# A change to a kernel

A Trainium2 kernel in Tile for eight cores. Each change is traced through the code before it is run; then its result is given, and at the end why.

## The inputs

From the reference program:

~~~python
kernel_name = 'mk_adj_ffn_d1_adj_r2_a5049e'
~~~

The reference program's inputs, by name, type and shape, before any split over the cores:

~~~text
x: bfloat16 [10000, 128]
adj: bfloat16 [10000, 10000]
L0_gnn_item_feat: bfloat16 [10000, 128]
L0_gnn_W_item: bfloat16 [128, 128]
L0_gnn_b_item: bfloat16 [128]
L0_gnn_W_user: bfloat16 [128, 128]
L0_gnn_b_user: bfloat16 [128]
L0_ffn_gate_w: bfloat16 [128, 8]
L0_ffn_gate_b: bfloat16 [8]
L0_ffn_W1: bfloat16 [8, 128, 256]
L0_ffn_b1: bfloat16 [8, 256]
L0_ffn_W2: bfloat16 [8, 256, 128]
L0_ffn_b2: bfloat16 [8, 128]
~~~

## The kernel

This version passes the check below.

~~~python
from concourse import bass, mybir
from concourse.kernels.custom_comms.operand import get_peer_info
from concourse.libnrt import ArmIdentity, PhysicalAddress
BF = mybir.dt.bfloat16
F32 = mybir.dt.float32
U32 = mybir.dt.uint32
ALU = mybir.AluOpType
ACT = mybir.ActivationFunctionType
ET = mybir.EngineType
NBLK = 10
ROWS = 1250
QC = 2500
NB = 40
FS = 320
FO = 32
NCH = 4
CB = NB // NCH
RANKS = list(range(8))
GROUPS = [(0, 4), (4, 7), (7, 9), (9, 10)]
PHYS = {ArmIdentity(k, n=128).logical: k for k in range(128)}
def route(logical):
    return get_peer_info(PhysicalAddress.from_phys(PHYS[logical]), PhysicalAddress.from_phys(PHYS[logical - logical % 8]))
def input_shard_spec():
    ax = ("core_a", "core_b", "hbm")
    return {"x": (ax, None), "adj": (ax, None)}
def kernel(tc, ins, outs):
    nc = tc.nc
    adj, x, feat = ins["adj"], ins["x"], ins["L0_gnn_item_feat"]
    out = outs[0]
    with (
        tc.sbuf_pool(name="const", bufs=1) as cp,
        tc.sbuf_pool(name="tr", bufs=2) as tp,
        tc.sbuf_pool(name="work", bufs=3) as wp,
        tc.sbuf_pool(name="work2", bufs=2) as wp2,
        tc.psum_pool(name="pagg", bufs=2) as pagg,
        tc.psum_pool(name="pmisc", bufs=1) as pm,
        tc.psum_pool(name="ph", bufs=2) as ph,
    ):
        nat = [cp.tile([128, 4, 4, 640], BF, name=f"nat{i}") for i in range(3)]
        F = cp.tile([128, NB, FS], BF, name="F")
        xs = cp.tile([128, NBLK, 128], BF, name="xs")
        w1 = cp.tile([128, 8, 256], BF, name="w1")
        w2 = cp.tile([128, 8, 2, 128], BF, name="w2")
        every = [cp.tile([128, 8, b - a, 128], BF, name=f"every{a}") for a, b in GROUPS]
        def ob(blk):
            i, (a, _) = next((i, g) for i, g in enumerate(GROUPS) if g[0] <= blk < g[1])
            return every[i][:, 0, blk - a, :]
        xnT = cp.tile([128, NBLK, 128], BF, name="xnT")
        mv1 = cp.tile([128, NBLK, 2], F32, name="mv1")
        rs1 = cp.tile([128, NBLK], F32, name="rs1")
        b1 = cp.tile([128, 2, 8], F32, name="b1")
        sa = [cp.tile([128, 131], BF, name=f"sa{i}") for i in range(2)]
        cwp = [cp.tile([128, 128], BF, name=f"cwp{i}") for i in range(2)]
        ys = [pm.tile([128, 4, 128], F32, name=f"y{i}") for i in range(2)]
        y = lambda e: ys[e % 2][:, e // 2 % 4, :]
        bank = lambda name: pm.tile([128, 512], F32, name=name)
        W = lambda name, shape, dt=F32: wp.tile(shape, dt, name=name)
        def load_adj(blk, ch):
            n = nat[blk % 3]
            c0 = ch * CB * 64
            w = min(CB * 64, QC - c0)
            for g in range(4):
                col = g * QC + c0
                if blk < 9:
                    nc.sync.dma_start(
                        out=n[g * 32:g * 32 + 32, ch, :, :w],
                        in_=adj[:1152, col:col + w].rearrange("(r j b) c -> b j r c", j=32, b=9)[blk])
                else:
                    base = adj[1152:, col:col + w]
                    nc.sync.dma_start(
                        out=n[g * 32:g * 32 + 26, ch, :, :w],
                        in_=bass.AP(base.tensor, base.offset, [[10000, 26], [24 * 10000, 4], [1, w]]))
            if blk == 3:
                nc.sync.dma_start(out=w2[:, 2 * ch:2 * ch + 2],
                                  in_=ins["L0_ffn_W2"][2 * ch:2 * ch + 2].rearrange("e (p k) d -> p e k d", k=2))
        def load_feat(ch):
            b0 = ch * CB
            b1_ = min(b0 + CB, NB - 1)
            for g in range(4):
                src = feat[g * QC:(g + 1) * QC, :]
                nc.sync.dma_start(
                    out=F[g * 32:g * 32 + 32, b0:b1_, FO:FO + 256],
                    in_=src[b0 * 64:b1_ * 64, :].rearrange("(b i q) c -> i b (q c)", i=32, q=2))
                if ch == NCH - 1:
                    nc.sync.dma_start(
                        out=F[g * 32:g * 32 + 2, NB - 1, FO:FO + 256],
                        in_=src[39 * 64:, :].rearrange("(i q) c -> i (q c)", q=2))
        def small(name, shape, src):
            t = cp.tile(shape, BF, name=name)
            nc.gpsimd.dma_start(out=t[:], in_=src)
            return t
        Ts, Ps = {}, {}
        def transpose_unit(blk, ch):
            if ch == 0:
                Ts[blk] = tp.tile([128, NB, 4, 32], U32, name="T")
            n = nat[blk % 3][:].bitcast(U32)
            nc.vector.transpose(
                out=Ts[blk][:, ch * CB:(ch + 1) * CB].rearrange("p b r j -> p r b j"),
                in_=n[:, ch, :, :].rearrange("p r (b i) -> p r b i", i=32))
        def stream_unit(blk, b0, n_):
            if b0 == 0:
                Ps[blk] = pagg.tile([128, 512], F32, name="P")
            Tb = Ts[blk][:].rearrange("p b r j -> p b (r j)").bitcast(BF).rearrange("p b (u q) -> p b u q", q=2)
            for b in range(b0, b0 + n_):
                for q in range(2):
                    nc.tensor.matmul(
                        Ps[blk][:, q:q + 129], lhsT=Tb[:, b, :, q], rhs=F[:, b, FO - 1 + q * 129:FO - 1 + q * 129 + 129],
                        start=(b == 0 and q == 0), stop=(b == NB - 1 and q == 1), skip_group_check=True)
        prologue = tc.manual_schedule(engines={ET.PE, ET.DVE, ET.Activation, ET.Pool, ET.SP})
        prologue.__enter__()
        nc.vector.memset(F[:, NB - 1, :], 0.0)
        nc.vector.memset(F[:, :, FO - 1:FO], 1.0)
        nc.vector.memset(F[:, :, FO + 256:FO + 257], 1.0)
        warm = cp.tile([1, 8], F32, name="warm")
        nc.vector.memset(warm[:], 0.0)
        nc.scalar.activation(out=warm[:], in_=warm[:], func=ACT.Gelu)
        wi_n = cp.tile([128, 128], BF, name="wi_n")
        wu_n = cp.tile([128, 128], BF, name="wu_n")
        for ch in range(NCH):
            load_adj(0, ch)
            load_feat(ch)
            if ch == 0:
                nc.sync.dma_start(out=xs[:, :9, :], in_=x[:1152, :].rearrange("(p b) c -> p b c", b=9))
            if ch == 1:
                nc.sync.dma_start(out=wi_n[:], in_=ins["L0_gnn_W_item"][:, :])
                nc.sync.dma_start(out=wu_n[:], in_=ins["L0_gnn_W_user"][:, :])
        ones = cp.tile([128, 128], F32, name="ones")
        nc.vector.memset(ones[:], 1.0)
        nc.vector.memset(xs[:, 9, :], 0.0)
        wi_p = cp.tile([128, 2, 128], BF, name="wi_p")
        nc.vector.memset(wi_p[:], 0.0)
        gb8 = cp.tile([128, 8], BF, name="gb8")
        nc.vector.memset(gb8[:], 0.0)
        b2 = cp.tile([128, 128], BF, name="b2")
        nc.vector.memset(b2[:], 0.0)
        b1n = cp.tile([128, 256], BF, name="b1n")
        nc.vector.memset(b1n[:], 0.0)
        mhalf = cp.tile([128, NBLK], F32, name="mhalf")
        nc.vector.memset(mhalf[:], -0.5)
        nc.gpsimd.memset(nat[0][:, 3, :, QC - 1920:], 0.0)
        ident = cp.tile([128, 128], F32, name="ident")
        nc.gpsimd.affine_select(out=ident[:], in_=ones[:], pattern=[[-1, 128]], base=0,
                                channel_multiplier=1, compare_op=ALU.is_equal, fill=0.0)
        identb = cp.tile([128, 128], BF, name="identb")
        nc.scalar.copy(out=identb[:], in_=ident[:])
        row = lambda e: identb[:, e:e + 1].broadcast_to([128, 128])
        for r in range(4):
            nc.gpsimd.dma_start(out=xs[r * 32:r * 32 + 26, 9, :], in_=x[1152 + r * 24:1152 + r * 24 + 26, :])
        nc.gpsimd.dma_start(out=b1n[0:8, :], in_=ins["L0_ffn_b1"][:, :])
        nc.gpsimd.dma_start(out=wi_p[:, 0, 0:1], in_=ins["L0_gnn_b_item"][:, None])
        nc.gpsimd.dma_start(out=wi_p[:, 1, 126:127], in_=ins["L0_gnn_b_item"][:, None])
        nc.gpsimd.dma_start(out=wi_p[:, 1, 127:128], in_=ins["L0_gnn_b_user"][:, None])
        nc.gpsimd.dma_start(out=gb8[0:1, :], in_=ins["L0_ffn_gate_b"][None, :])
        gw_b = small("gw_b", [128, 8], ins["L0_ffn_gate_w"][:, :])
        nc.gpsimd.dma_start(out=b2[0:8, :], in_=ins["L0_ffn_b2"][:, :])
        for t in sa:
            nc.gpsimd.memset(t[:, 130:131], 1.0)
        for t in cwp:
            nc.gpsimd.memset(t[:], 0.0)
        for i in (1, 2):
            nc.gpsimd.memset(nat[i][:, 3, :, QC - 1920:], 0.0)
        wiT = cp.tile([128, 2, 128], BF, name="wiT")
        wuT = cp.tile([128, 128], BF, name="wuT")
        gw = cp.tile([128, 8], F32, name="gw")
        iota = cp.tile([128, 8], F32, name="iota")
        for ch in range(NCH):
            load_adj(1, ch)
        for ch in range(NCH):
            load_adj(2, ch)
            nc.sync.dma_start(out=w1[:, 2 * ch:2 * ch + 2], in_=ins["L0_ffn_W1"][2 * ch:2 * ch + 2].rearrange("e d h -> d e h"))
        def ln_stats(b0, b1_):
            for blk in range(b0, b1_):
                st = wp.tile([128, 6], F32, name="st1")
                nc.vector.bn_stats(out=st[:], in_=xs[:, blk, :])
                nc.vector.bn_aggr(out=mv1[:, blk, :], in_=st[:])
        def ln_x():
            for blk in range(NBLK):
                nc.vector.tensor_scalar(out=ob(blk), in0=xs[:, blk, :], scalar1=mv1[:, blk, 0:1],
                                        scalar2=rs1[:, blk:blk + 1], op0=ALU.subtract, op1=ALU.mult)
        def ln_xT(b0, b1_):
            ptb = bank("C")[:].bitcast(BF)
            for blk in range(b0, b1_):
                nc.tensor.transpose(ptb[:, (blk - b0) * 128:(blk - b0 + 1) * 128], ob(blk), identb[:])
            nc.scalar.copy(out=xnT[:, b0:b1_, :], in_=ptb[:, :(b1_ - b0) * 128])
        def setup_weights():
            ptb = bank("A")[:].bitcast(BF)
            nc.scalar.copy(out=wi_p[:, 0, 1:128], in_=wi_n[:, 0:127])
            nc.scalar.copy(out=wi_p[:, 1, 125:126], in_=wi_n[:, 127:128])
            for k in range(2):
                nc.tensor.transpose(ptb[:, k * 128:k * 128 + 128], wi_p[:, k, :], identb[:])
            nc.tensor.transpose(ptb[:, 256:384], wu_n[:], identb[:])
            for k in range(2):
                nc.tensor.transpose(ptb[:, 384 + 128 * k:512 + 128 * k], b1nv[:, k, :], identb[:])
            nc.scalar.copy(out=wiT[:].rearrange("p k c -> p (k c)"), in_=ptb[:, 0:256])
            nc.scalar.copy(out=wuT[:], in_=ptb[:, 256:384])
            nc.scalar.copy(out=b1[:], in_=ptb[:, 384:640].rearrange("p (k e) -> p k e", k=2)[:, :, 0:8])
            nc.scalar.mul(out=gb8[:], in_=gb8[:], mul=0.5)
            nc.scalar.mul(out=gw[:], in_=gw_b[:], mul=0.5)
        def rstd_x():
            nc.gpsimd.tensor_scalar(out=rs1[:], in0=mv1[:, :, 1], scalar1=1e-5, scalar2=None, op0=ALU.add)
            nc.gpsimd.tensor_tensor(out=rs1[:], in0=rs1[:], in1=mhalf[:], op=ALU.pow)
            for e in range(8):
                nc.gpsimd.memset(iota[:, e:e + 1], float(e))
        def prologue_step(g):
            if g == 0:
                ln_x()
            if g == 2:
                setup_weights()
            if g in (5, 6, 7):
                ln_xT((g - 5) * 4, min((g - 4) * 4, NBLK))
        b1nv = b1n[:].rearrange("e (p k) -> e k p", k=2)
        transpose_unit(0, 0)
        ln_stats(0, 8)
        transpose_unit(0, 1)
        ln_stats(8, 10)
        rstd_x()
        load_adj(3, 0)
        load_adj(3, 1)
        prologue.__exit__(None, None, None)
        w1v = w1[:].rearrange("d e (p k) -> d e k p", k=2)
        class Post:
            def __init__(self, blk):
                self.blk = blk
            def sums_out(self):
                nc.scalar.copy(out=sa[self.blk % 2][:, 0:130], in_=Ps[self.blk][:, 0:130])
            def sums_T(self):
                ptb = bank("A")[:].bitcast(BF)
                nc.tensor.transpose(ptb[:, 0:128], sa[self.blk % 2][:, 0:128], identb[:])
                nc.tensor.transpose(ptb[:, 128:256], sa[self.blk % 2][:, 3:131], identb[:])
                self.aT = W("aT", [128, 2, 128], BF)
                nc.scalar.copy(out=self.aT[:].rearrange("p k c -> p (k c)"), in_=ptb[:, 0:256])
            def gnn(self):
                self.p2 = bank("A")
                p2 = self.p2[:, 0:128]
                nc.tensor.matmul(p2, lhsT=xnT[:, self.blk, :], rhs=wuT[:], start=True, stop=False)
                for k in range(2):
                    nc.tensor.matmul(p2, lhsT=self.aT[:, k, :], rhs=wiT[:, k, :], start=False, stop=(k == 1))
            def resid(self):
                self.x1 = W("x1", [128, 128])
                nc.vector.scalar_tensor_tensor(out=self.x1[:], in0=self.p2[:, 0:128], scalar=0.0, in1=xs[:, self.blk, :],
                                               op0=ALU.max, op1=ALU.add)
            def stats(self):
                self.st = W("st", [128, 6])
                nc.vector.bn_stats(out=self.st[:], in_=self.x1[:])
            def aggr(self):
                self.mv = W("mv", [128, 2])
                nc.vector.bn_aggr(out=self.mv[:], in_=self.st[:])
            def rstd(self):
                self.rs = W("rs", [128, 1])
                nc.gpsimd.tensor_scalar(out=self.rs[:], in0=self.mv[:, 1:2], scalar1=1e-5, scalar2=None, op0=ALU.add)
                nc.gpsimd.tensor_tensor(out=self.rs[:], in0=self.rs[:], in1=mhalf[:, 0:1], op=ALU.pow)
            def norm(self):
                nm = W("nm", [128, 1])
                nc.gpsimd.tensor_scalar(out=nm[:], in0=self.mv[:, 0:1], scalar1=self.rs[:], scalar2=-1.0, op0=ALU.mult, op1=ALU.mult)
                self.xn = W("xn", [128, 128])
                nc.scalar.activation(out=self.xn[:], in_=self.x1[:], func=ACT.Identity, bias=nm[:], scale=self.rs[:])
            def norm_dve(self):
                self.xn = W("xn", [128, 128])
                nc.vector.tensor_scalar(out=self.xn[:], in0=self.x1[:], scalar1=self.mv[:, 0:1], scalar2=self.rs[:],
                                        op0=ALU.subtract, op1=ALU.mult)
            def norm_T(self, fast=False, at="A"):
                p3 = bank(at)
                nc.tensor.transpose(p3[:, 0:128], self.xn[:], ident[:])
                self.nT = W("nT", [128, 128])
                self.nTb = W("nTb", [128, 128], BF)
                if fast:
                    nc.vector.tensor_copy(out=self.nTb[:], in_=p3[:, 0:128])
                    nc.scalar.copy(out=self.nT[:], in_=p3[:, 0:128])
                else:
                    nc.scalar.copy(out=self.nT[:], in_=p3[:, 0:128])
                    nc.gpsimd.tensor_copy(out=self.nTb[:], in_=self.nT[:])
            def gate(self, at="C"):
                self.p4 = bank(at)
                nc.tensor.matmul(self.p4[:, 0:8], lhsT=row(0), rhs=gb8[:], start=True, stop=False)
                nc.tensor.matmul(self.p4[:, 0:8], lhsT=self.nT[:], rhs=gw[:], start=False, stop=True)
            def top(self):
                self.mx = W("mx", [128, 8])
                nc.vector.max(out=self.mx[:], in_=self.p4[:, 0:8])
            def top_i(self):
                self.ix = W("ix", [128, 8], U32)
                nc.vector.max_index(out=self.ix[:], in_max=self.mx[:], in_values=self.p4[:, 0:8])
            def tanh(self):
                self.th = W("th", [128, 8])
                nc.scalar.activation(out=self.th[:], in_=self.p4[:, 0:8], func=ACT.Tanh, scale=-1.0, bias=self.mx[:, 0:1])
            def mask(self, eng=None):
                eng = eng or nc.gpsimd
                ixf = W("ixf", [128, 2])
                eng.tensor_copy(out=ixf[:], in_=self.ix[:, 0:2])
                m0 = W("m0", [128, 8])
                eng.tensor_scalar(out=m0[:], in0=iota[:], scalar1=ixf[:, 0:1], scalar2=None, op0=ALU.is_equal)
                self.m = W("m1", [128, 8])
                eng.tensor_scalar(out=self.m[:], in0=iota[:], scalar1=ixf[:, 1:2], scalar2=None, op0=ALU.is_equal)
                eng.tensor_add(out=self.m[:], in0=self.m[:], in1=m0[:])
            def den(self):
                self.de = W("de", [128, 8])
                nc.vector.tensor_scalar(out=self.de[:], in0=self.th[:], scalar1=1.0, scalar2=None, op0=ALU.add)
            def den_r(self):
                nc.vector.reciprocal(out=self.de[:], in_=self.de[:])
            def exps(self):
                self.sm = W("sm", [128, 1])
                self.ex = W("ex", [128, 8])
                nc.vector.scalar_tensor_tensor(out=self.ex[:], in0=self.th[:], scalar=1.0, in1=self.de[:],
                                               op0=ALU.subtract, op1=ALU.mult, accum_out=self.sm[:])
            def sum_r(self):
                nc.vector.reciprocal(out=self.sm[:], in_=self.sm[:])
            def weights(self):
                self.cw = W("cw", [128, 8])
                nc.vector.scalar_tensor_tensor(out=self.cw[:], in0=self.ex[:], scalar=self.sm[:], in1=self.m[:],
                                               op0=ALU.mult, op1=ALU.mult)
            def weights_b(self, eng=None):
                (eng or nc.gpsimd).tensor_copy(out=cwp[self.blk % 2][:, 0:8], in_=self.cw[:])
            def weights_T(self, fast=False):
                ptb = bank("C")[:].bitcast(BF)
                nc.tensor.transpose(ptb[:, 0:128], cwp[self.blk % 2][:], identb[:])
                self.cT = W("cT", [128, 128], BF)
                if fast:
                    nc.vector.tensor_copy(out=self.cT[:], in_=ptb[:, 0:128])
                else:
                    nc.scalar.copy(out=self.cT[:], in_=ptb[:, 0:128])
            def bias2(self):
                self.p6 = bank("C")
                nc.tensor.matmul(self.p6[:, 0:128], lhsT=self.cT[:], rhs=b2[:], start=True, stop=True)
            def resid2(self):
                self.w = W("w", [128, 128])
                nc.vector.tensor_add(out=self.w[:], in0=self.p6[:, 0:128], in1=self.x1[:])
            def ffn1(self, e):
                if e == 0:
                    self.h1 = wp2.tile([128, 16, 128], BF, name="h1")
                hp = ph.tile([128, 4, 128], F32, name="hp")
                for k in range(2):
                    nc.tensor.matmul(hp[:, k, :], lhsT=w1v[:, e, k, :], rhs=self.nTb[:], start=True, stop=True)
                for k in range(2):
                    nc.scalar.activation(out=self.h1[:, 2 * e + k, :], in_=hp[:, k, :], func=ACT.Gelu, bias=b1[:, k, e:e + 1])
            def ffn1_bias(self, c4):
                hp = ph.tile([128, 4, 128], F32, name="hp")
                for k in range(4):
                    nc.tensor.matmul(hp[:, k, :], lhsT=b1nv[:, k % 2, :], rhs=row(c4 * 2 + k // 2),
                                     start=(k == 0), stop=False, skip_group_check=True)
                return hp
            def ffn1_pair(self, c4, hp):
                if c4 == 0:
                    self.h1 = wp2.tile([128, 16, 128], BF, name="h1")
                for k in range(4):
                    nc.tensor.matmul(hp[:, k, :], lhsT=w1v[:, c4 * 2 + k // 2, k % 2, :], rhs=self.nTb[:],
                                     start=False, stop=True, skip_group_check=True)
                nc.scalar.activation(out=self.h1[:, c4 * 4:c4 * 4 + 4, :], in_=hp[:], func=ACT.Gelu)
            def ffn2(self, e, y=y):
                for k in range(2):
                    nc.tensor.matmul(y(e), lhsT=self.h1[:, 2 * e + k, :], rhs=w2[:, e, k, :], start=(k == 0), stop=(k == 1))
            def scale(self, e):
                self.z = wp2.tile([128, 128], F32, name=f"z{e % 4}")
                nc.scalar.activation(out=self.z[:], in_=y(e), func=ACT.Identity, scale=self.cw[:, e:e + 1])
                self.zs = getattr(self, "zs", []) + [self.z]
            def add(self, e):
                nc.gpsimd.tensor_add(out=self.zs[e][:], in0=self.zs[e][:], in1=self.zs[e - 1][:])
            def finish(self):
                nc.gpsimd.tensor_add(out=ob(self.blk), in0=self.zs[7][:], in1=self.w[:])
            def acc(self, e, y=y):
                if e == 1:
                    self.v = W("v", [128, 128])
                    nc.vector.tensor_scalar(out=self.v[:], in0=y(e), scalar1=self.cw[:, e:e + 1], scalar2=None, op0=ALU.mult)
                else:
                    t = self.v if e % 2 else self.w
                    nc.vector.scalar_tensor_tensor(out=t[:], in0=y(e), scalar=self.cw[:, e:e + 1], in1=t[:],
                                                   op0=ALU.mult, op1=ALU.add)
                if e == 7:
                    nc.vector.tensor_add(out=ob(self.blk), in0=self.v[:], in1=self.w[:])
            def op(self, o, part):
                if part == 0:
                    if 18 <= o < 26: self.scale(o - 18)
                    if 20 <= o < 27: self.add(o - 19)
                    if o == 27: self.finish()
                if part == 1:
                    if o == 0: self.sums_out()
                    if o == 1: self.sums_T()
                    if o == 2: self.gnn()
                    if o == 3: self.resid()
                    if o == 4: self.stats()
                    if o == 5:
                        self.aggr()
                        self.rstd()
                    if o == 7: self.norm()
                    if o == 8: self.norm_T()
                    if o == 9: self.gate()
                    if o == 10: self.top()
                    if o == 11:
                        self.top_i()
                        self.tanh()
                    if o == 12:
                        self.mask()
                        self.den()
                    if o == 13: self.den_r()
                    if o == 14: self.exps()
                    if o == 15: self.sum_r()
                    if o == 16:
                        self.weights()
                        self.weights_b()
                    if o == 20: self.weights_T()
                    if o == 21: self.bias2()
                    if o == 22: self.resid2()
                if part == 2:
                    if 10 <= o < 18: self.ffn1(o - 10)
                    if 17 <= o < 25: self.ffn2(o - 17)
        def send(i):
            for arm in tc.SwitchCoreId([ET.Pool], n=128):
                r = arm.logical % 8
                if r:
                    to = route(arm.logical)
                    cc.remote_dma(every[i][:, r], every[i][:, 0], remote_sem=cc.sems[i], pid=to.peer_pid,
                                  routing_id=to.peer_routing_id, dma_engine_mask=to.peer_dma_mask)
                else:
                    cc.wait_entry_barrier(synchronizes=[every[i][:, 0]])
        def store(i):
            b0, b1_ = GROUPS[i]
            ranks = out[:, :].rearrange("(r i) c -> r i c", r=8)
            for arm in tc.SwitchCoreId([ET.Pool, ET.SP], n=128):
                if arm.logical % 8 == 0:
                    n = sum(route(arm.logical + q).peer_dma_mask.bit_count() for q in RANKS[1:])
                    cc.wait_inc(cc.sems[i], n, acquire=[every[i][:, 1:]])
                    if b1_ <= 9:
                        nc.sync.dma_start(
                            out=ranks[:, :1152].rearrange("r (p b) c -> p r b c", b=9)[:, :, b0:b1_],
                            in_=every[i][:])
                    else:
                        for g in range(4):
                            n_ = 24 if g < 3 else 26
                            nc.sync.dma_start(
                                out=ranks[:, 1152 + 24 * g:1152 + 24 * g + n_].rearrange("r j c -> j r c"),
                                in_=every[i][g * 32:g * 32 + n_, :, 0, :])
        posts = [Post(b) for b in range(NBLK)]
        with (
            tc.collective(replica_groups=[RANKS], shared_outs=[t[:] for t in every], sems=len(GROUPS)) as cc,
            tc.manual_schedule(engines={ET.PE, ET.DVE, ET.Activation, ET.Pool, ET.SP}),
        ):
            ahead = 1
            for g in range(8 * NBLK):
                k, sl = divmod(g, 8)
                def post(part):
                    for b in range(max(k - 4, 0), k):
                        posts[b].op(g - 8 * (b + 1), part)
                post(0)
                post(2)
                stream_unit(k, sl * 5, 5)
                if g % 2 == 0 or g == 37:
                    while ahead < min(g // 2 + (1 if 8 <= g < 37 else 2), NCH * NBLK - 1):
                        ahead += 1
                        n, ch = divmod(ahead, NCH)
                        transpose_unit(n, ch)
                        if n + 3 < NBLK:
                            load_adj(n + 3, ch)
                if g < 8:
                    prologue_step(g)
                post(1)
                if g == 60:
                    send(0)
                if g == 72:
                    store(0)
            p6, p7, p8, p9 = posts[6:]
            def pair(p, c4):
                p.ffn1_pair(c4, p.ffn1_bias(c4))
            p9.sums_out()
            p9.sums_T()
            p8.norm_T(fast=True, at="C")
            p7.ffn1(6)
            p7.weights()
            p7.weights_b(nc.vector)
            p6.op(24, 0)
            p6.op(24, 2)
            p9.gnn()
            p9.resid()
            p9.stats()
            p9.aggr()
            p9.rstd()
            p8.gate()
            p7.ffn1(7)
            p8.top()
            p8.top_i()
            pair(p8, 0)
            p8.tanh()
            for o in (25, 26, 27):
                p6.op(o, 0)
            p8.mask()
            for e in range(4):
                p7.ffn2(e)
            pair(p8, 1)
            p9.norm_dve()
            for e in range(4, 8):
                p7.ffn2(e)
            for e in range(4):
                p7.scale(e)
                if e:
                    p7.add(e)
            p9.norm_T(fast=True)
            p8.den()
            p8.den_r()
            p8.exps()
            pair(p8, 2)
            p9.gate(at="A")
            p8.sum_r()
            pair(p9, 0)
            p9.top()
            p8.weights()
            p9.top_i()
            p8.weights_b(nc.vector)
            p9.tanh()
            p9.mask()
            p7.weights_T(fast=True)
            p7.bias2()
            p7.resid2()
            pair(p8, 3)
            p9.den()
            for e in range(4, 8):
                p7.scale(e)
                p7.add(e)
            send(1)
            p7.finish()
            pair(p9, 1)
            p8.weights_T(fast=True)
            p8.bias2()
            p9.den_r()
            p8.resid2()
            y8 = [pagg.tile([128, 4, 128], F32, name="P") for _ in range(2)]
            y8 = (lambda t: lambda e: t[e // 4][:, e % 4, :])(y8)
            for e in range(4):
                p8.ffn2(e, y8)
            p9.exps()
            p8.acc(0, y8)
            p8.acc(1, y8)
            p9.sum_r()
            pair(p9, 2)
            p8.acc(2, y8)
            p9.weights()
            p8.acc(3, y8)
            p9.weights_b(nc.vector)
            for e in range(4, 8):
                p8.ffn2(e, y8)
            p9.weights_T(fast=True)
            p9.bias2()
            pair(p9, 3)
            for e in range(4, 8):
                p8.acc(e, y8)
            send(2)
            y9 = [*ys, bank("A")[:].rearrange("p (k c) -> p k c", c=128), ph.tile([128, 4, 128], F32, name="hp")]
            y9 = (lambda t: lambda e: t[e // 2][:, e % 2, :])(y9)
            for e in range(8):
                p9.ffn2(e, y9)
            p9.resid2()
            for e in range(8):
                p9.acc(e, y9)
            send(3)
            for i in (1, 2, 3):
                store(i)
~~~

## The check

Each version is built for the chip and then run in the instruction-level simulator with its race detector on. The run must end, and the outputs must be finite and agree with the reference within bounds. A version can fail by a data race, a semaphore race, a deadlock, NaN or inf, wrong values, a read of memory that it has not written, or a refusal by the build. The simulator fills memory that was never written with NaN and refuses most reads of bytes that still belong to an earlier tile. Tile gives a tile its slot at its first write; tiles of one tag take their slots in the order in which the code first writes them, while other ready work may be reordered; a deadlock over slots is found when the kernel is built. The race detector takes semaphore waits and drains, with what follows from them, as order. Queue order serves between TensorE's matmuls and transposes, except in the row-tile case below; on another engine it does not order a compute instruction's write after an earlier compute instruction's read, whatever the distance. It also counts as data races, when nothing orders them, two engines on one PSUM bank and 32-partition quadrant, reads included; two matmuls from different row tiles of one tiling mode into one bank and quadrant; and two Pool instructions in which different Q7 cores both read or both write the same 16 partitions, the cores being counted from each operand's start partition. A wait on an engine's compute instruction covers its earlier compute instructions. Most reads of SBUF or PSUM bytes last written under another tensor's name are refused, padding included.

## Change 1, to the kernel above

~~~diff
--- before.py
+++ after.py
@@ -339,14 +339,17 @@
                 return hp
             def ffn1_pair(self, c4, hp):
                 if c4 == 0:
-                    self.h1 = wp2.tile([128, 16, 128], BF, name="h1")
+                    self.h1 = tp.tile([128, 16, 128], BF, name="T")
                 for k in range(4):
                     nc.tensor.matmul(hp[:, k, :], lhsT=w1v[:, c4 * 2 + k // 2, k % 2, :], rhs=self.nTb[:],
                                      start=False, stop=True, skip_group_check=True)
                 nc.scalar.activation(out=self.h1[:, c4 * 4:c4 * 4 + 4, :], in_=hp[:], func=ACT.Gelu)
-            def ffn2(self, e, y=y):
+            def ffn2(self, e, y=y, bias=False):
+                if bias:
+                    nc.tensor.matmul(y(e), lhsT=row(e), rhs=b2[:], start=True, stop=False)
                 for k in range(2):
-                    nc.tensor.matmul(y(e), lhsT=self.h1[:, 2 * e + k, :], rhs=w2[:, e, k, :], start=(k == 0), stop=(k == 1))
+                    nc.tensor.matmul(y(e), lhsT=self.h1[:, 2 * e + k, :], rhs=w2[:, e, k, :],
+                                     start=(k == 0 and not bias), stop=(k == 1))
             def scale(self, e):
                 self.z = wp2.tile([128, 128], F32, name=f"z{e % 4}")
                 nc.scalar.activation(out=self.z[:], in_=y(e), func=ACT.Identity, scale=self.cw[:, e:e + 1])
@@ -360,11 +363,12 @@
                     self.v = W("v", [128, 128])
                     nc.vector.tensor_scalar(out=self.v[:], in0=y(e), scalar1=self.cw[:, e:e + 1], scalar2=None, op0=ALU.mult)
                 else:
-                    t = self.v if e % 2 else self.w
-                    nc.vector.scalar_tensor_tensor(out=t[:], in0=y(e), scalar=self.cw[:, e:e + 1], in1=t[:],
+                    t = self.v if e % 2 else self.acc_to
+                    first = self.acc_from if e == 0 else t
+                    nc.vector.scalar_tensor_tensor(out=t[:], in0=y(e), scalar=self.cw[:, e:e + 1], in1=first[:],
                                                    op0=ALU.mult, op1=ALU.add)
                 if e == 7:
-                    nc.vector.tensor_add(out=ob(self.blk), in0=self.v[:], in1=self.w[:])
+                    nc.vector.tensor_add(out=ob(self.blk), in0=self.v[:], in1=self.acc_to[:])
             def op(self, o, part):
                 if part == 0:
                     if 18 <= o < 26: self.scale(o - 18)
@@ -441,8 +445,8 @@
                 post(0)
                 post(2)
                 stream_unit(k, sl * 5, 5)
-                if g % 2 == 0 or g == 37:
-                    while ahead < min(g // 2 + (1 if 8 <= g < 37 else 2), NCH * NBLK - 1):
+                if g % 2 == 0:
+                    while ahead < min(g // 2 + (1 if g >= 8 else 2), NCH * NBLK - 1):
                         ahead += 1
                         n, ch = divmod(ahead, NCH)
                         transpose_unit(n, ch)
@@ -461,90 +465,92 @@
             p9.sums_out()
             p9.sums_T()
             p8.norm_T(fast=True, at="C")
+            p6.ffn2(7)
             p7.ffn1(6)
+            p6.scale(6)
             p7.weights()
             p7.weights_b(nc.vector)
-            p6.op(24, 0)
-            p6.op(24, 2)
+            p7.ffn1(7)
+            p6.scale(7)
             p9.gnn()
             p9.resid()
             p9.stats()
             p9.aggr()
             p9.rstd()
+            p6.add(5)
+            p6.add(6)
+            p6.add(7)
+            p6.finish()
             p8.gate()
-            p7.ffn1(7)
             p8.top()
             p8.top_i()
             pair(p8, 0)
             p8.tanh()
-            for o in (25, 26, 27):
-                p6.op(o, 0)
-            p8.mask()
+            p8.mask(nc.vector)
             for e in range(4):
                 p7.ffn2(e)
             pair(p8, 1)
             p9.norm_dve()
+            p8.den()
+            p7.scale(0)
+            p7.scale(1)
+            p7.add(1)
+            p9.norm_T(fast=True)
+            p8.den_r()
+            p8.exps()
+            p8.sum_r()
+            p8.weights()
+            p8.weights_b(nc.vector)
+            pair(p8, 2)
+            p9.gate(at="A")
+            pair(p9, 0)
+            p7.scale(2)
+            p7.scale(3)
+            p7.add(2)
+            p7.add(3)
+            p9.top()
+            p9.top_i()
+            p9.tanh()
+            p9.mask(nc.vector)
+            pair(p8, 3)
             for e in range(4, 8):
                 p7.ffn2(e)
-            for e in range(4):
-                p7.scale(e)
-                if e:
-                    p7.add(e)
-            p9.norm_T(fast=True)
-            p8.den()
-            p8.den_r()
-            p8.exps()
-            pair(p8, 2)
-            p9.gate(at="A")
-            p8.sum_r()
-            pair(p9, 0)
-            p9.top()
-            p8.weights()
-            p9.top_i()
-            p8.weights_b(nc.vector)
-            p9.tanh()
-            p9.mask()
-            p7.weights_T(fast=True)
+            p7.weights_T()
+            pair(p9, 1)
+            p9.den()
             p7.bias2()
-            p7.resid2()
-            pair(p8, 3)
-            p9.den()
-            for e in range(4, 8):
-                p7.scale(e)
-                p7.add(e)
-            send(1)
-            p7.finish()
-            pair(p9, 1)
-            p8.weights_T(fast=True)
-            p8.bias2()
-            p9.den_r()
-            p8.resid2()
             y8 = [pagg.tile([128, 4, 128], F32, name="P") for _ in range(2)]
             y8 = (lambda t: lambda e: t[e // 4][:, e % 4, :])(y8)
             for e in range(4):
                 p8.ffn2(e, y8)
+            p7.resid2()
+            p9.den_r()
+            p8.weights_T()
             p9.exps()
-            p8.acc(0, y8)
-            p8.acc(1, y8)
             p9.sum_r()
+            p9.weights()
+            for e in range(4, 8):
+                p7.scale(e)
+                p7.add(e)
+            p7.finish()
+            p8.bias2()
             pair(p9, 2)
-            p8.acc(2, y8)
-            p9.weights()
-            p8.acc(3, y8)
-            p9.weights_b(nc.vector)
             for e in range(4, 8):
                 p8.ffn2(e, y8)
-            p9.weights_T(fast=True)
-            p9.bias2()
+            send(1)
+            p8.resid2()
+            p8.acc_from = p8.acc_to = p8.w
+            for e in range(8):
+                p8.acc(e, y8)
+            y9 = [*ys, bank("A")[:].rearrange("p (k c) -> p k c", c=128), pm.tile([128, 4, 128], F32, name="C")]
+            y9 = (lambda t: lambda e: t[e // 2][:, e % 2, :])(y9)
+            for e in range(4):
+                p9.ffn2(e, y9, bias=True)
             pair(p9, 3)
             for e in range(4, 8):
-                p8.acc(e, y8)
+                p9.ffn2(e, y9, bias=True)
             send(2)
-            y9 = [*ys, bank("A")[:].rearrange("p (k c) -> p k c", c=128), ph.tile([128, 4, 128], F32, name="hp")]
-            y9 = (lambda t: lambda e: t[e // 2][:, e % 2, :])(y9)
-            for e in range(8):
-                p9.ffn2(e, y9)
-            p9.resid2()
+            p9.acc_from, p9.acc_to = p9.x1, W("w", [128, 128])
             for e in range(8):
                 p9.acc(e, y9)
             send(3)
~~~

### Trace

1. Hunks in order.
   - `ffn1_pair`: `self.h1` moves from `wp2` tag "h1" to `tp` tag "T" (bufs=2).
   - `ffn2`: optional matmul `row(e)` x `b2` opens the group, and `start` on k=0 becomes conditional.
   - `acc`: `self.w` becomes `acc_to`, with `acc_from` read at e=0.
   - Main loop: the `g == 37` case goes, and the lookahead is 1 from g=8 on.
   - Tail: p6's last experts, p7's scale/add, the DVE masks, the bias path of p9 (no `weights_b`, `weights_T`, `bias2`, `resid2`), `send(1)` and `send(2)` are all reordered. `y9` takes tag "C" of `pm` in place of "hp" of `ph`.

2. Lookahead: is a chunk transposed before it is streamed? Iteration g streams block g//8, b from (g%8)*5, which is chunk (g%8)//2, or unit g//2. `stream_unit` comes before the transposes in the same iteration, so an even g needs unit g//2 issued by g-2.
   - At g=0 the limit is 2 and ahead becomes 2. At g=6 it is 3+2=5. At g=8 it is 4+1=5, so nothing is added. g=10 reads unit 5, which exists, and adds 6. g=12 reads 6.
   - Middle: g=38 gives limit 20. g=40 streams unit 20 (block 5, chunk 0), issued at 38.
   - Last: g=76 gives limit min(39, 39), so unit 39 is issued. g=78 streams block 9 b=30..34, unit 39.
   
   Every unit exists just in time. At g=70 unit 36 creates `Ts[9]`, whose slot held `Ts[7]`, last streamed at g=63. The `load_adj` calls follow transposes as before, the last for n=6. This closes.

3. Tag "T". The tiles in order are `Ts[0]`..`Ts[9]`, p8.h1, p9.h1. p8.h1 takes the slot of `Ts[8]` (last matmul at g=71), p9.h1 that of `Ts[9]` (last matmul at g=79). Both precede `pair(p8, 0)` in the code, and the ACT Gelu that first writes h1 waits for PE reads that stand earlier on PE. A `T` tile is 40*4*32*4 = 20480 bytes per partition and h1 is 16*128*2 = 4096, so it fits.
   
   Are stale T bytes read? `ffn2(e)` reads rows 2e and 2e+1, and `pair(c4)` writes rows 4c4..4c4+3. p8.ffn2(0..3) follows pairs 0 and 1, and p8.ffn2(4..7) follows pair 3. p9.ffn2(0..3) follows pairs 0 to 2, and p9.ffn2(4..7) follows `pair(p9, 3)`. No row is read before it is written as h1.

4. What is left of p6 and p7 after g=79? For p6, o=79-56=23: `scale(5)`, `add(4)` and `ffn2(6)` are done. Left are ffn2(7), scale(6), scale(7), add(5..7) and finish; the tail has each once, with ffn2(7) before scale(7). p6.w came at o=22. p7 stands at o=15, with ffn1(0..5) done and `sum_r` issued; 6, 7 and `weights` follow. p8 stands at o=7 (norm), then `norm_T`. Nothing is missing.

5. z tags, bufs=2. p6.scale(7) takes z3 from p5's e=7, already consumed. p7.scale(0) takes the slot of p6 e=0, last read by p6.add(1). p7.scale(4..7) take the slots of p6 e=4..7, last read by add(5), add(6), add(7) and finish, all earlier in the code. p7.add runs 1, 2, 3, then 4..7 beside their scales, so `zs[e - 1]` is always the running sum. No slot waits on a later instruction.

6. Work tiles with bufs=3: can p9 overwrite something live? p9.cw replaces p6.cw, whose last readers are p6.scale(6) and scale(7), early in the tail; p7.cw stays for the late p7.scale(4..7). p9's `W("w", ...)` is first written in acc(0), after p7.w and p8.w, and takes p6.w's slot, read by p6.finish. x1 of p7, p8 and p9 fill three slots, so p9.x1 is alive for acc(0). The m1, th, de, ix and mx tiles of p9 displace those of p6, consumed before its weights at o=16.

7. PSUM tag "A" (bufs=1): p9.sums_T, p9.gnn (read by resid), p9.norm_T (both copies inside it), p9.gate (top, top_i, tanh), then y9's third tile. Tag "C": p8.norm_T, p8.gate (read by p8.top, top_i, tanh), p7.weights_T, p7.bias2 (p7.resid2), p8.weights_T, p8.bias2 (p8.resid2), then y9's fourth tile. Each last reader stands before the next tile's first write. p8.weights_T follows p7.resid2, and y9 follows p8.resid2. Tag "P": Ps[8] and Ps[9] were read by `sums_out` before y8. The banks are 4 of `pm`, 2 of `pagg`, 2 of `ph`, so 8, unchanged; [128, 4, 128] F32 is 2 KiB.

8. Does a `start` wipe a live group or collide with a reader? The Trainium skill's PSUM page says `first_mm` clears bits over the bank, not data, so an opened group must be finished before another `start` there. In `ffn2` with bias the three matmuls of one e are consecutive: bias (start), k=0 (no start, adds), k=1 (stop). y9(0) is complete when y9(1) opens in `ys[0]`. p7.ffn2(4) opens in `ys[0]` after 0 and 2 are complete. p6.ffn2(7) opens in `ys[1]` after 5 is complete. As ys, y8 and y9 are Tile tensors, PE and ACT or DVE on one bank are serialized. y9(0..3) waits for p7.scale(7), earlier on ACT.

9. Arithmetic of the bias. `row(e)` has lhsT[k, m] = identb[k, e], so the product is b2[e, n] in every row m. acc then sums cw[e]*(h·W2+b2[e]), which with x1 equals the old x1 + cw·b2 + sum. `b2` is memset and its rows 0..7 loaded in the prologue. The operands are bf16 with K=128 from SBUF, the form `gate` already uses with `row(0)`. In `acc`, e=0 reads x1 and writes the fresh w; e=1 creates v; even e accumulate in w, odd in v; e=7 adds them. p8 has from = to = p8.w, set after resid2. p9 never uses `self.w`.

10. `mask(nc.vector)`: uint32 to fp32 copy, two is_equal comparisons with fp32 [128,1] scalars, one add; all are SBUF on VectorE, starting at partition 0. The Trainium skill's VectorE page warns that same-engine read-after-write of such a scalar needs a semaphore; these are ordinary Tile accesses, so Tile tracks ixf and m. `ix` is written by top_i before each mask, and `m` exists before `weights`.

11. `cwp`: p7 uses [1], p8 uses [0], and p9 no longer writes. p8.weights_b comes after p6.weights_T (o=20), and p7.weights_T later still finds [1] intact.

12. Sends. `send(1)` (blocks 4..6) follows p6.finish. `send(2)` (7, 8) follows p7.finish and p8.acc(7). `send(3)` follows p9.acc(7). Their order and semaphores are unchanged, and `store` is untouched. Pool before send(1) waits only for producers earlier in the code.

13. All dependencies point backwards in code order, so no cycle appears, and SBUF does not grow. The riskiest new access is the Gelu write of p9.h1 into the slot of `Ts[9]`; it closes on the last `stream_unit(k, sl * 5, 5)` at g=79, before any pair. Next is the just-in-time transpose, closed by the limit 39 at g=76. The forecast is a pass.

Verdict before the run: it passes the check (chance of passing: 90 in 100).

### Result

The version passed the check.

## Why change 1 passed

A near version deadlocked:

~~~text
concourse.bass_interp.DeadlockException: Deadlock detected!
Tile h1_2722 (needed by I-2727, InstActivation from kernel.py::346) is waiting for a slot of tag 'h1' (without tag= or offset=, a tile's tag is its name) of pool 'work2' (bufs=2); all of that tag's slots are held by h1_2425, h1_2648.
If the tiles on a line above must be live at the same time, raise bufs= for their tag or give some of them another tag.
Core 0, ins I-2729, InstActivation from kernel.py::355 deadlocked waiting for instruction I-2727, InstActivation from kernel.py::346 to start in instruction I-2729
[cut]
~~~

From that version to this one:

~~~diff
--- before.py
+++ after.py
@@ -340,5 +340,5 @@
             def ffn1_pair(self, c4, hp):
                 if c4 == 0:
-                    self.h1 = wp2.tile([128, 16, 128], BF, name="h1")
+                    self.h1 = tp.tile([128, 16, 128], BF, name="T")
                 for k in range(4):
                     nc.tensor.matmul(hp[:, k, :], lhsT=w1v[:, c4 * 2 + k // 2, k % 2, :], rhs=self.nTb[:],
~~~

The tightest place is `pair(p9, 0)`. The change moves it ahead of the loop holding `p7.ffn2(e)` for e=4..7, so three h1 tiles overlap: p7.h1 is still to be read, p8.h1 is in use, p9.h1 is starting. `self.h1 = tp.tile([128, 16, 128], BF, name="T")` keeps this right: p8.h1 and p9.h1 take the slots of `Ts[8]` and `Ts[9]`, whose last matmuls (g=71 and g=79) are already issued. p7.h1 keeps its slot in `work2`.

The near version differs only in that line. There p9.h1 needs one of two 'h1' slots; the message says they are held by h1_2425 and h1_2648, likely p7's and p8's. The Gelu I-2727 waits for p7's last `ffn2`. I-2729, by its statement an activation of `scale`, likely `p7.scale(2)`, stands behind it on ACT. `p7.ffn2(4)` writes the bank that `p7.scale(2)` reads and comes later in the code, so the circle likely closes there.

The deciding rule, from the code's `bufs=2` and the message: a tile's first write waits until a slot of its tag is free. Before the change, 'h1' sufficed because all p7's `ffn2` preceded `pair(p9, 0)`.

On a chip. No chip run of this version is shown, and a pass in the simulator leaves that open.

The trace in hindsight. The forecast was right. Step 3 decided it: it followed p8.h1 and p9.h1 into the slots of `Ts[8]` and `Ts[9]` and closed on their last matmuls at g=71 and g=79; step 13 named the same access as riskiest. It did not say that three h1 tiles overlap, which is why the move was needed.

Step 6 is false where it says p6's m1 is "consumed before its weights at o=16": `weights` itself reads `self.m` at o=16. The slot is still free by then, since p9's mask comes in the tail. Step 8 is loose on y9(0..3): y9(0) and y9(1) lie in `ys[0]`, which p7 last reads in `p7.scale(6)`; only y9(2) and y9(3), in `ys[1]`, need `p7.scale(7)`. Both scales stand earlier in the code, so its conclusion holds.

The pass settles, for the simulator, the just-in-time transposes of step 2 and the bank sharing of step 8.

To carry over. When a reordered tail starts a later block's tile before an earlier block's last reader, count the live tiles of that tag against `bufs`; if one moves to another tag, check that the tag's previous tiles have had their last read in code order.
